# A change to a kernel

A Trainium2 kernel in raw Bass. Each change is traced through the code before it is run; then its result is given, and at the end why.

## The inputs

From the reference program:

~~~python
kernel_name = 'mk_adj_seq_d1_adj_512_87d4fe'
~~~

The reference program's inputs, by name, type and shape:

~~~text
x: float32 [8192, 512]
adj: int32 [8192, 8192]
L0_gnn_W: float32 [512, 64]
L0_gnn_a: float32 [128, 1]
L0_gnn_fc_w: float32 [512, 64]
L0_gnn_fc_b: float32 [512]
L0_gnn_ln1_g: float32 [512]
L0_gnn_ln1_b: float32 [512]
L0_gnn_ln2_g: float32 [512]
L0_gnn_ln2_b: float32 [512]
L0_gnn_fc1_w: float32 [1024, 512]
L0_gnn_fc1_b: float32 [1024]
L0_gnn_fc2_w: float32 [512, 1024]
L0_gnn_fc2_b: float32 [512]
~~~

## The kernel

This version passes the check below. Parts that the changes do not touch are left out, as marked.

~~~python
from contextlib import ExitStack
import numpy as np
import concourse.bass as bass
from concourse import mybir
ALU = mybir.AluOpType
ACT = mybir.ActivationFunctionType
AX_X = mybir.AxisListType.X
RMAX = bass.bass_isa.ReduceOp.max
F32 = mybir.dt.float32
F32R = mybir.dt.float32r
BF16 = mybir.dt.bfloat16
I32 = mybir.dt.int32
P = 128
N = 8192
D = 512
F = D // 8
HID = 2 * D
SLOPE = 0.2
EPS = 1e-5
KT = D // P
HT = HID // P
NT = N // P
BLK = 512
NB = N // BLK
TB = BLK // P
PAIR = 2
NQ = NT // PAIR
RA = 4
RM = 2
SUB = 256
NS = BLK // SUB
TS = SUB // P
GROUP_CHAIN = 2
EPI_CHAIN = 6
MLP_CHAIN = 2
FC1_AT = (0, 1, 3, 4, 5, 7, 8, 9)
GELU_AT = tuple(c + 2 for c in FC1_AT)
SPLIT_AT = tuple(c + 3 for c in FC1_AT)
FC2_AT = tuple(c + 4 for c in FC1_AT)
FC_AT = (5, 7)
X2_AT = (7, 9)
XN_AT = (8, 11)
XT_AT = (9, 12)
HI_AT = (11, 14)
LO_AT = (12, 15)
Y_AT = 15
STORE_AT = 5
# ... lines 48 to 53 stand in the diff
    with ctx:
        def sb(name, shape, dt):
            return ctx.enter_context(nc.sbuf_tensor(name, shape, dt))
        def bank(name):
            return ctx.enter_context(nc.psum_tensor(name, [P, 512], F32))
        def sem(name):
            return ctx.enter_context(nc.semaphore(name))
        wpos = sb("wpos", [P, NT, 2 * F], F32R)
        wneg = sb("wneg", [P, NT, 2 * F], F32R)
        fc1_hi = sb("fc1_hi", [P, KT, HID], F32R)
        fc1_lo = sb("fc1_lo", [P, KT, HID], F32R)
        fc2_hi = sb("fc2_hi", [P, HT, D], F32R)
        fc2_lo = sb("fc2_lo", [P, HT, D], F32R)
        mpos = sb("mpos", [P, RM, PAIR * BLK], F32R)
        mneg = sb("mneg", [P, RM, PAIR * BLK], F32R)
        h2_hi = sb("h2_hi", [P, KT, SUB], F32R)
        h2_lo = sb("h2_lo", [P, KT, SUB], F32R)
        m_hi = sb("m_hi", [P, 2, SUB], F32R)
        m_lo = sb("m_lo", [P, 2, SUB], F32R)
        fcw2 = sb("fcw2", [P, D], F32)
        ident = sb("ident", [P, P], F32)
        ones = sb("ones", [P, P], F32)
        negd = sb("negd", [P, NT], F32)
        den_pos = sb("den_pos", [P, NT, 3], BF16)
# ... lines 78 to 94 stand in the diff
        wh_all = part(26, 16).rearrange("p (t f) -> p t f", t=NT)
        full = part(0, 16).rearrange("p (t f) -> p t f", t=NT)
        sact = part(16, 2)[0:NT, 0:3 * P].rearrange("p (c n) -> p c n", c=3)
        adj_ring = part(0, 16).bitcast(I32).rearrange("p (r n) -> p r n", r=RA)
        sign_ring = part(16, 4).bitcast(BF16).rearrange("p (r n) -> p r n", r=RM)
        s_bc = part(20, 4).rearrange("p (r n) -> p r n", r=2)
        a_bc = part(24, 2)
        c_bc = part(26, 2)
        comb = part(28, 2)
        x2 = [part(30 + 4 * i, 4).rearrange("p (t n) -> p t n", t=TS) for i in range(2)]
        xn = part(38, 2)
        tmp = xn
        gl = part(40, 2).rearrange("p (r n) -> p r n", r=2)
        fcb_bc = part(42, 2)
        tail3 = part(40, 1).bitcast(BF16)[0:3, :]
        bias3 = part(44, 1).bitcast(BF16)
        ones3 = part(45, 1).bitcast(BF16)[:, 0:P]
        small = part(42, 4)
        wsb = small[:, 0:KT * F].rearrange("p (k f) -> p k f", k=KT)
        a2 = sb("a2", [F, 2], F32)
        g1 = sb("g1", [P, KT], F32)
        b1 = sb("b1", [P, KT], F32)
        g2 = sb("g2", [P, KT], F32)
        b2 = sb("b2", [P, KT], F32)
        fc1b = sb("fc1b", [P, HT], F32)
        small = small[:, KT * F:].rearrange("p (a n) -> p a n", n=NT)
        sd = small[:, 0:2, :]
        sac = small[:, 2:5, :]
        cols = small[:, 5:9, :]
        bd = small[:, 9:11, :]
        dmax = sb("dmax", [P, 2], F32)
        warm = sb("warm", [P, 2], F32)
        no_nb = sb("no_nb", [P, TB], F32)
        den1 = sb("den1", [P, TB], F32)
        rden = sb("rden", [P, TB], F32)
# ... lines 130 to 147 stand in the diff
        var1 = sem("var1")
        rstd1 = sem("rstd1")
        xn1 = sem("xn1")
        xt1 = sem("xt1")
        h1 = sem("h1")
        wht_ps = sem("wht_ps")
        wht_sb = sem("wht_sb")
        whj_ps = sem("whj_ps")
        whj_sb = sem("whj_sb")
        dmax_part = sem("dmax_part")
        dmax_all = sem("dmax_all")
        cols_set = sem("cols_set")
        exps_set = sem("exps_set")
        sact_ps = sem("sact_ps")
        sact_sb = sem("sact_sb")
        sac_out = sem("sac_out")
        mean_ps = sem("mean_ps")
        split_chain = sem("split_chain")
# ... lines 166 to 186 left out
        bias_chain = sem("bias_chain")
        bias3_made = sem("bias3_made")
# ... lines 189 to 205 left out
        y_made = sem("y_made")
        out_done = [sem("out_done0"), sem("out_done1")]
        block = ctx.enter_context(nc.Block())
        CONSTS = 10
        def has_store(ib, half):
            return not isinstance(ib, int) or 0 <= 2 * ib - 4 + half < 2 * NB - 2
        def blocks(eng, emit):
            emit(0, 0, True, ((False, False), (False, False)))
            emit(1, 1, True, ((False, True), (True, True)))
            with eng.Fori(1, NB // 2) as bi:
                emit(bi * 2, 0, True, ((True, True), (True, True)))
                emit(bi * 2 + 1, 1, True, ((True, True), (True, True)))
            emit(NB, 0, False, ((True, True), (True, True)))
# ... lines 219 to 226 stand in the diff
                             (g1[:, :], ln1_g), (b1[:, :], ln1_b), (g2[:, :], ln2_g), (b2[:, :], ln2_b),
                             (fc1b[:, :], fc1_b),
# ... lines 229 to 235 stand in the diff
                    sp.wait_ge(xin_free, g + 1)
                    sp.dma_start(xin[par], xg[bass.ds(g, 1)].rearrange("g p t n -> (g p) t n")
                                 ).then_inc(xin_in[par], 16)
            sp.wait_ge(sact_sb, 3)
            for c in range(3):
# ... lines 241 to 252 stand in the diff
                    n = 2 * ib - 3 + half
                    if attn:
                        sp.wait_ge(adj_free, ib * NQ + (q + 1))
# ... lines 256 to 261 stand in the diff
                            sp.dma_start(dst, sac_dram[k:k + 1, bass.ds(ib * BLK, BLK)]
                                         .broadcast_to([P, BLK])).then_inc(ac_in, 16)
                        sp.wait_ge(s_free, ib + 1)
                        nxt = (ib + 1) % NB
                        sp.dma_start(s_bc[:, 1 - par, :], sac_dram[0:1, bass.ds(nxt * BLK, BLK)]
                                     .broadcast_to([P, BLK])).then_inc(s_in[1 - par], 16)
                    odd = half % 2
                    if c == STORE_AT and has_store(ib, half):
                        sp.wait_ge(y_made, n * TS + TS)
                        sp.sem_inc(carrier, 1)
                        sp.dma_start(os_[bass.ds(n - 1, 1)].rearrange("n p t d -> (n p) t d"), x2[odd]
                                     ).then_inc(out_done[odd], 16)
                    if c == LOAD_AT and front:
                        if has_store(ib, half):
                            sp.wait_ge(out_done[odd], (ib - 1) * 16)
                            sp.sem_inc(carrier, 1)
                        sp.dma_start(x2[odd], xs[bass.ds(n + 1, 1)].rearrange("n p t d -> (n p) t d")
                                     ).then_inc(x_in[odd], 16)
            blocks(sp, block_sp)
            for n in range(2 * NB - 2, 2 * NB):
                sp.wait_ge(y_made, n * TS + 2 * TS)
                sp.dma_start(os_[n], x2[n % 2]).then_inc(out_done[n % 2], 16)
            for odd in range(2):
                sp.wait_ge(out_done[odd], NB * 16)
            sp.wait_ge(s_in[0], (NB // 2 + 1) * 16)
        @block.gpsimd
        def _(pool):
            pool.memset(warm[:, :], 0.0).then_inc(consts_set, 1)
# ... lines 290 to 302 stand in the diff
                    n = 2 * ib - 3 + half
# ... lines 304 to 309 stand in the diff
                                                   ).then_inc(xb_made, 1)
                        for t in range(TS):
                            if front and c == X2_AT[t]:
                                pool.wait_ge(var2, n * TS + (TS + t + 1))
                                pool.tensor_tensor(rstd[:, t:t + 1], var_eps[:, t:t + 1],
                                                   minus_half[:, t:t + 1], ALU.pow).then_inc(rstd2, 1)
                        for h in range(HT):
                            if back and c == SPLIT_AT[h]:
                                pool.wait_ge(mhi_made, n * HT + (h + 1))
                                pool.tensor_tensor(m_lo[:, h % 2, :], gl[:, h % 2, :],
                                                   m_hi[:, h % 2, :].bitcast(F32), ALU.subtract
                                                   ).then_inc(m_made, 1)
            blocks(pool, block_pool)
        @block.scalar
        def _(act):
            act.sem_inc(masks, 2 * RM)
            act.sem_inc(whj_sb, 2)
# ... lines 327 to 352 stand in the diff
            act.wait_ge(phase1_done, 1)
            def block_act(ib, par, attn, steps):
                act.activation(warm[:, 1:2], warm[:, 0:1], ACT.Gelu)
                for q in range(NQ):
                    half, c = divmod(q, HALF)
                    back, front = steps[half]
                    n = 2 * ib - 3 + half
                    if attn:
                        act.wait_ge(signed, ib * NQ + (q + 1))
                        act.wait_ge(masks_free, ib * NQ + (q + 1))
                        src = sign_ring[:, q % RM, :]
                        act.activation(mpos[:, q % RM, :], src, ACT.Relu, scale=2.0).then_inc(masks, 1)
                        act.activation(mneg[:, q % RM, :], src, ACT.Relu, scale=-2.0).then_inc(masks, 1)
                    for h in range(HT):
                        if back and c == GELU_AT[h]:
                            act.wait_ge(f_ps, n * HT + (h + 2))
                            act.wait_ge(m_made, n * HT + (h + 1))
                            act.activation(gl[:, h % 2, :], ps_f[h % 2][:, 0:SUB], ACT.Gelu,
                                           bias=fc1_bias[:, h:h + 1]).then_inc(gelu_made, 1)
                    for t in range(TS):
                        if front and c == HI_AT[t]:
                            act.wait_ge(xt2, n * TS + (TS + t + 2))
                            if t == 0:
                                act.wait_ge(f_ps, n * HT + (HT + 1))
                            act.copy(h2_hi[:, :, t * P:(t + 1) * P],
                                     ps_x[:, :].rearrange("p (k n) -> p k n", k=KT)).then_inc(h2hi_made, 1)
            blocks(act, block_act)
        @block.vector
        def _(dve):
            dve.memset(mean_wh[:, :], 0.0).then_inc(consts_set, 1)
            dve.sem_inc(xin_free, 2)
            dve.sem_inc(adj_free, RA)
# ... lines 385 to 431 stand in the diff
            dve.wait_ge(dmax_all, 1)
            dve.tensor_scalar(cols[:, 0, :], sd[:, 1, :], dmax[:, 1:2], None, ALU.subtract).then_inc(cols_set, 1)
            dve.tensor_scalar(cols[:, 1, :], sd[:, 0, :], dmax[:, 1:2], None, ALU.add).then_inc(cols_set, 1)
            dve.tensor_scalar(cols[:, 2, :], sd[:, 0, :], dmax[:, 1:2], 0.0, ALU.add, ALU.min).then_inc(cols_set, 1)
            dve.tensor_scalar(cols[:, 3, :], sd[:, 0, :], dmax[:, 1:2], 0.0, ALU.add, ALU.max).then_inc(cols_set, 1)
            dve.wait_ge(exps_set, 2)
            step = 1
# ... lines 439 to 479 stand in the diff
                return (ib - par) * 8 + 16
            def sign(ib, par, q):
                dve.wait_ge(masks, ib * (2 * NQ) + (2 * q + 2))
                for u in range(PAIR):
                    j = PAIR * q + u
                    ins = dve.tensor_scalar(sign_ring[:, q % RM, u * BLK:(u + 1) * BLK], s_bc[:, par, :],
                                            negd[:, j:j + 1], 0.5, ALU.is_ge, ALU.subtract)
                ins.then_inc(sign_made, 1)
                if q == NQ - 1:
                    dve.wait_ge(sign_made, ib * NQ + NQ)
                    dve.sem_inc(s_free, 1)
            def mask_sign(ib, q):
                k = ib * NQ + q
                dve.wait_ge(sign_made, k + 1)
                dve.wait_ge(adj_in[q % RA], ib * (16 * NQ // RA) + 16 * (q // RA + 1))
                dve.scalar_tensor_tensor(out=sign_ring[:, q % RM, :], in0=adj_ring[:, q % RA, :], scalar=0.0,
                                         in1=sign_ring[:, q % RM, :], op0=ALU.is_gt, op1=ALU.mult
                                         ).then_inc(signed, 1)
                dve.wait_ge(signed, k + 1)
                dve.sem_inc(adj_free, 1)
            def epilogue(ib, q):
                e = ib * EPI_CHAIN
                if q == 0:
# ... lines 503 to 505 left out
                    dve.tensor_tensor(comb, a_bc, ps_pos[:, :], ALU.mult).then_inc(epi_chain, 1)
                    dve.tensor_tensor(tmp, c_bc, ps_neg[:, :], ALU.mult).then_inc(epi_chain, 1)
                    dve.wait_ge(epi_chain, e + 1)
                    h = P // 2
                    dve.tensor_tensor(a_bc[0:h, :], a_bc[0:h, :], ps_den[0:h, :], ALU.mult).then_inc(den_parts, 1)
                    dve.tensor_tensor(a_bc[h:P, :], c_bc[h:P, :], ps_den[h:P, :], ALU.mult).then_inc(den_parts, 1)
                if q == 1:
                    dve.wait_ge(den_parts, ib * 2 + 2)
                    dve.sem_inc(attn_ps_free, 1)
                    dve.wait_ge(epi_chain, e + 2)
                    dve.tensor_tensor(comb, comb, tmp, ALU.add).then_inc(epi_chain, 1)
                if q == 3:
                    dve.wait_ge(den_col, ib + 1)
                    dve.tensor_scalar(no_nb[:, :], ps_x[:, 0:TB], 0.0, None, ALU.is_equal).then_inc(epi_chain, 1)
                    dve.wait_ge(epi_chain, e + 4)
                    dve.tensor_tensor(den1[:, :], no_nb[:, :], ps_x[:, 0:TB], ALU.add).then_inc(epi_chain, 1)
                    dve.wait_ge(epi_chain, e + 5)
                    dve.sem_inc(den_col_read, 1)
                    dve.reciprocal(rden[:, :], den1[:, :]).then_inc(epi_chain, 1)
                if q == 5:
# ... lines 526 to 529 left out
                    dve.scalar_tensor_tensor(out=comb, in0=c_bc, scalar=mean_wh[:, 0:1], in1=comb,
                                             op0=ALU.mult, op1=ALU.add).then_inc(comb_made, 1)
                    dve.wait_ge(comb_made, ib + 1)
                    dve.sem_inc(ac_free, 1)
            def rows_and_stats(n, half, t):
# ... lines 535 to 538 left out
                dve.scalar_tensor_tensor(out=slot, in0=ps_x[:, :], scalar=rden[:, tile:tile + 1], in1=slot,
                                         op0=ALU.mult, op1=ALU.add).then_inc(x2_made, 1)
                dve.wait_ge(x2_made, n * TS + (t + 1))
                dve.bn_stats(stats[:, t, :], slot).then_inc(mlp_chain, 1)
                dve.wait_ge(mlp_chain, c + 1)
                dve.sem_inc(carrier, 1)
                dve.bn_aggr(mv[:, t, :], stats[:, t, :]).then_inc(mlp_chain, 1)
                dve.wait_ge(mlp_chain, c + 2)
                dve.tensor_scalar(var_eps[:, t:t + 1], mv[:, t, 1:2], EPS, None, ALU.add).then_inc(var2, 1)
            def normalise(n, half, t):
                dve.wait_ge(rstd2, n * TS + (t + 1))
                dve.wait_ge(xt2, n * TS + (t + 1))
                dve.tensor_scalar(xn, x2[half][:, t, :], mv[:, t, 0:1], rstd[:, t:t + 1],
                                  ALU.subtract, ALU.mult).then_inc(xn2, 1)
            def low_half(n, t):
                dve.wait_ge(h2hi_made, n * TS + (t + 1))
                cut = slice(t * P, (t + 1) * P)
                dve.tensor_tensor(h2_lo[:, :, cut], ps_x[:, :].rearrange("p (k n) -> p k n", k=KT),
                                  h2_hi[:, :, cut].bitcast(F32), ALU.subtract).then_inc(h2_made, 1)
            def gelu_high(n, h):
                dve.wait_ge(gelu_made, n * HT + (h + 3))
                dve.wait_ge(m_free, n * HT + (h + 1))
                dve.tensor_copy(m_hi[:, h % 2, :], gl[:, h % 2, :]).then_inc(mhi_made, 1)
            def finish_rows(n, half):
                dve.wait_ge(y_ps, n + 1)
                for t in range(TS):
                    slot = x2[1 - half][:, t, :]
                    dve.tensor_tensor(slot, ps_y[t][:, :], slot, ALU.add).then_inc(y_made, 1)
            def block_dve(ib, par, attn, steps):
                if attn:
                    dve.wait_ge(s_in[par], s_loads(ib, par))
                    sign(ib, par, 0)
                for q in range(NQ):
                    half, c = divmod(q, HALF)
                    back, front = steps[half]
                    n = 2 * ib - 3 + half
                    if attn:
# ... lines 576 to 581 stand in the diff
                        if back and c == SPLIT_AT[h]:
                            gelu_high(n, h)
                    for t in range(TS):
                        if front and c == LO_AT[t]:
                            low_half(n + 1, t)
                        if front and c == X2_AT[t]:
                            rows_and_stats(n + 1, half, t)
                        if front and c == XN_AT[t]:
                            normalise(n + 1, half, t)
                    if back and c == Y_AT:
                        finish_rows(n, half)
# ... lines 593 to 641 stand in the diff
                if q == 0:
                    pe.wait_ge(attn_ps_free, ib + 1)
                r = q % RM
                for u in range(PAIR):
                    j = PAIR * q + u
                    cut = slice(u * BLK, (u + 1) * BLK)
                    pe.matmul(ps_pos[:, :], wpos[:, j, :], mpos[:, r, cut], start=(j == 0), stop=(j == NT - 1))
                    pe.matmul(ps_neg[:, :], wneg[:, j, :], mneg[:, r, cut], start=(j == 0), stop=(j == NT - 1))
                for c, (m, dw) in enumerate(((mpos, den_pos), (mneg, den_neg))):
                    for u in range(PAIR):
                        j = PAIR * q + u
                        o = 32 * (2 * c + u)
                        half = m[:, r, u * BLK:(u + 1) * BLK].bitcast(BF16)[:, 1::2]
                        ins = pe.matmul(ps_den[o:o + 3, :], dw[:, j, :], half, start=(q == 0), stop=(q == NQ - 1),
                                        tile_position=(0, o))
                ins.then_inc(masks_free, 1)
                if q == NQ - 1:
                    pe.wait_ge(masks_free, ib * NQ + (NQ + RM))
                    pe.sem_inc(attn_ps, 1)
            def denominators(ib, q):
                if q == 1:
                    pe.wait_ge(den_parts, ib * 2 + 2)
                    for t in range(TB):
                        ins = pe.matmul(ps_x[:, t:t + 1], a_bc[:, t * P:(t + 1) * P], ones[:, 0:1],
                                        start=True, stop=True)
                    ins.then_inc(den_col, 1)
                if q == 3:
                    pe.wait_ge(den_col_read, ib + 1)
                    pe.matmul(ps_x[:, :], ones[:, :], a_bc, start=True, stop=True).then_inc(den_sum, 1)
            def fc(ib, n, half, t):
# ... lines 672 to 676 left out
                if half == NS - 1 and t == TS - 1:
                    pe.wait_ge(fc_ps, n * TS + TS)
                    pe.sem_inc(comb_free, 1)
            def transpose_rows(n, t):
# ... lines 681 to 684 left out
                for k in range(KT):
                    ins = pe.transpose(ps_x[:, k * P:(k + 1) * P], xn[:, k * P:(k + 1) * P], ident[:, :])
                ins.then_inc(xt2, 1)
            def fc1(n, h):
                if h == 0:
                    pe.wait_ge(h2_made, n * TS + (TS + 1))
                pe.wait_ge(gelu_made, n * HT + (h + 1))
                cut = slice(h * P, (h + 1) * P)
                i = 0
                for wt, v in ((fc1_hi, h2_hi), (fc1_lo, h2_hi), (fc1_hi, h2_lo)):
                    for k in range(KT):
                        ins = pe.matmul(ps_f[h % 2][:, 0:SUB], wt[:, k, cut], v[:, k, :],
# ... lines 697 to 705 stand in the diff
                for t in range(TS):
                    cut = slice(t * P, (t + 1) * P)
                    for i, (m, wt) in enumerate(((m_hi, fc2_hi), (m_hi, fc2_lo), (m_lo, fc2_hi))):
                        ins = pe.matmul(ps_y[t][:, :], m[:, h % 2, cut], wt[:, h, :],
                                        start=False, stop=(h == HT - 1 and i == 2))
                ins.then_inc(m_free, 1)
                if h == HT - 1:
# ... lines 713 to 719 stand in the diff
                    back, front = steps[half]
# ... lines 721 to 729 stand in the diff
                        if front and c == XT_AT[t]:
                            transpose_rows(n + 1, t)
                        if front and c == FC_AT[t]:
                            fc(ib - 1, n + 1, half, t)
                    if attn:
                        attention(ib, q)
            blocks(pe, block_pe)
def kernel(**inputs):
    import concourse.bacc as bacc
    from concourse.bass_utils import run_bass_kernel_spmd
    nc = bacc.Bacc("TRN2", target_bir_lowering=False, num_devices=1)
    g = {k.replace("L0_gnn_", ""): np.asarray(v) for k, v in inputs.items()}
    adj = g["adj"].reshape(NB, BLK, NQ, PAIR, P).transpose(0, 2, 4, 3, 1).reshape(NB, NQ, P, PAIR * BLK)
    def columns(v):
        return v.reshape(-1, P).T
    arrays = {
        "x": g["x"], "adj_tiles": adj, "w": g["W"], "a": g["a"].reshape(2, F).T,
        "fc_wt": g["fc_w"].T, "fc_b": g["fc_b"].reshape(1, D),
        "ln1_g": columns(g["ln1_g"]), "ln1_b": columns(g["ln1_b"]),
        "ln2_g": columns(g["ln2_g"]), "ln2_b": columns(g["ln2_b"]),
        "fc1_wt": g["fc1_w"].T, "fc1_b": columns(g["fc1_b"]),
        "fc2_wt": g["fc2_w"].T, "fc2_b": g["fc2_b"].reshape(1, D),
# ... lines 752 to 756 left out
    out = nc.dram_tensor("out", (N, D), F32, kind="ExternalOutput").ap()
# ... lines 758 to 760 left out
~~~

## The check

Each version is built for the chip and then run in the instruction-level simulator with its race detector on. The run must end, and the outputs must be finite and agree with the reference within bounds. A version can fail by a data race, a semaphore race, a deadlock, NaN or inf, wrong values, a read of memory that it has not written, or a refusal by the build. The simulator fills memory that was never written with NaN and refuses most reads of bytes that still belong to an earlier tile.

## Change 1, to the kernel above

~~~diff
--- before.py
+++ after.py
@@ -48,6 +48,12 @@
 LOAD_AT = 6
 BIAS_AT = 6
 HALF = NQ // NS
+BIAS_MM_AT = 5
+FC1_PREP_AT = 7
+STAGE2_AT = 15
+FC2_PREP_AT = 16
+ROWS_AT = 24
+BIAS3_AT = 26
 def gat_layer(nc, x, adj_tiles, w, a, fc_wt, fc_b, ln1_g, ln1_b, ln2_g, ln2_b,
               fc1_wt, fc1_b, fc2_wt, fc2_b, ident_in, out):
     ctx = ExitStack()
@@ -78,17 +84,19 @@
         den_neg = sb("den_neg", [P, NT, 3], BF16)
         mean_wh = sb("mean_wh", [P, 1], F32)
         fc1_bias = sb("fc1_bias", [P, HT], F32)
-        stats = sb("stats", [P, TB, 6], F32)
-        mv = sb("mv", [P, TB, 2], F32)
+        stats_2 = sb("stats_2", [P, 2, TB, 6], F32)
+        mv_2 = sb("mv_2", [P, 2, TB, 2], F32)
+        rstd_2 = sb("rstd_2", [P, 2, TB], F32)
+        stats, mv, rstd = stats_2[:, 0], mv_2[:, 0], rstd_2[:, 0]
         var_eps = sb("var_eps", [P, TB], F32)
         minus_half = sb("minus_half", [P, TB], F32)
-        rstd = sb("rstd", [P, TB], F32)
         KIB = 256
         arena = sb("arena", [P, 46 * KIB], F32)
         def part(start, kib):
             return arena[:, start * KIB:(start + kib) * KIB]
-        stage1 = part(0, 16).rearrange("p (k n) -> p k n", k=KT)
-        stage2 = part(16, 16).rearrange("p (k n) -> p k n", k=HT)
+        stage = part(28, 16)
+        stage1 = stage.rearrange("p (k n) -> p k n", k=KT)
+        stage2 = stage.rearrange("p (k n) -> p k n", k=HT)
         xin = [part(8 * i, 8).rearrange("p (t n) -> p t n", t=TB) for i in range(2)]
         ht = part(16, 8).rearrange("p (k n) -> p k n", k=KT)
         wht = part(24, 2)
@@ -130,18 +138,24 @@
         sac_dram = nc.dram_tensor("sac_dram", (3, N), F32, kind="Internal").ap()
         banks = [bank(f"bank{i}") for i in range(8)]
         ps_t = banks[0:4]
-        ps_wht, ps_whj, ps_sd, ps_misc = banks[4:8]
+        ps_wht = banks[4:6]
+        ps_whj, ps_misc = banks[6:8]
+        ps_sd = ps_whj[:, TB * F:]
         ps_pos, ps_neg, ps_den, ps_x = banks[0:4]
         ps_f = banks[4:6]
         ps_y = banks[6:8]
         consts_in = sem("consts_in")
-        stage_in = [sem("stage1_in"), sem("stage2_in")]
+        stage1_in = sem("stage1_in")
+        stage2_in = sem("stage2_in")
+        stage1_read = sem("stage1_read")
+        stage2_read = sem("stage2_read")
+        hi_copied = sem("hi_copied")
+        full_made = sem("full_made")
         rows_in = sem("rows_in")
         carrier = sem("carrier")
         consts_set = sem("consts_set")
         prep_chain = sem("prep_chain")
         bias_mm = sem("bias_mm")
-        prep_done = sem("prep_done")
         xin_in = [sem("xin_in0"), sem("xin_in1")]
         xin_free = sem("xin_free")
         group_chain = sem("group_chain")
@@ -219,8 +233,6 @@
             emit(NB + 1, 1, False, ((True, False), (False, False)))
         @block.sync
         def _(sp):
-            sp.dma_start(stage1, fc1_wt.rearrange("(k p) n -> p k n", p=P)).then_inc(stage_in[0], 16)
-            sp.dma_start(stage2, fc2_wt.rearrange("(k p) n -> p k n", p=P)).then_inc(stage_in[1], 16)
             for dst, src in ((ident[:, :], ident_in),
                              (wsb, w.rearrange("(k p) n -> p k n", p=P)),
                              (a2[:, :], a),
@@ -229,7 +241,6 @@
                              (fcw2[0:F, :], fc_wt), (fcw2[F:P, :], fc_wt)):
                 sp.dma_start(dst, src).then_inc(consts_in, 16)
             xg = x.rearrange("(g t p) n -> g p t n", t=TB, p=P)
-            sp.wait_ge(prep_done, 1)
             with sp.Fori(0, NB // 2) as gi:
                 for par in range(2):
                     g = gi * 2 + par
@@ -241,12 +252,11 @@
                 sp.dma_start(sac_dram[c].rearrange("(t p) -> t p", p=P), sact[:, c, :]).then_inc(sac_out, 16)
             sp.wait_ge(sac_out, 48)
             sp.wait_ge(phase1_done, 1)
-            sp.dma_start(fcb_bc, fc_b.broadcast_to([P, D])).then_inc(rows_in, 16)
-            sp.dma_start(xn[0:3, :], fc2_b.broadcast_to([3, D])).then_inc(rows_in, 16)
             sp.dma_start(s_bc[:, 0, :], sac_dram[0:1, 0:BLK].broadcast_to([P, BLK])).then_inc(s_in[0], 16)
             xs = x.rearrange("(n t p) d -> n p t d", t=TS, p=P)
             os_ = out.rearrange("(n t p) d -> n p t d", t=TS, p=P)
             def block_sp(ib, par, attn, steps):
+                first = isinstance(ib, int) and ib == 0
                 for q in range(NQ):
                     half, c = divmod(q, HALF)
                     back, front = steps[half]
@@ -256,6 +266,15 @@
                         sp.dma_start(adj_ring[:, q % RA, :],
                                      adj_tiles[bass.ds(ib, 1), q].rearrange("b p n -> (b p) n")
                                      ).then_inc(adj_in[q % RA], 16)
+                    if first and q == 1:
+                        sp.dma_start(stage1, fc1_wt.rearrange("(k p) n -> p k n", p=P)).then_inc(stage1_in, 16)
+                    if first and q == STAGE2_AT:
+                        sp.wait_ge(stage1_read, 1)
+                        sp.dma_start(stage2, fc2_wt.rearrange("(k p) n -> p k n", p=P)).then_inc(stage2_in, 16)
+                    if first and q == ROWS_AT:
+                        sp.wait_ge(stage2_read, 1)
+                        sp.dma_start(fcb_bc, fc_b.broadcast_to([P, D])).then_inc(rows_in, 16)
+                        sp.dma_start(xn[0:3, :], fc2_b.broadcast_to([3, D])).then_inc(rows_in, 16)
                     if attn and q == 3 * HALF // 4:
                         sp.wait_ge(ac_free, ib + 1)
                         for k, dst in ((1, a_bc), (2, c_bc)):
@@ -290,13 +309,14 @@
             pool.memset(ones[:, :], 1.0).then_inc(consts_set, 1)
             pool.memset(minus_half[:, :], -0.5).then_inc(consts_set, 1)
             pool.wait_ge(consts_set, 4)
-            with pool.Fori(0, NB) as g:
-                pool.wait_ge(var1, g + 1)
-                pool.tensor_tensor(rstd[:, :], var_eps[:, :], minus_half[:, :], ALU.pow).then_inc(rstd1, 1)
+            with pool.Fori(0, NB // 2) as gi:
+                for par in range(2):
+                    pool.wait_ge(var1, gi * 2 + (par + 1))
+                    pool.tensor_tensor(rstd_2[:, par, :], var_eps[:, :], minus_half[:, :], ALU.pow
+                                       ).then_inc(rstd1, 1)
             pool.wait_ge(dmax_part, 1)
             pool.partition_all_reduce(dmax[:, 1:2], dmax[:, 0:1], P, RMAX).then_inc(dmax_all, 1)
             pool.wait_ge(phase1_done, 1)
-            pool.wait_ge(rows_in, 32)
             def block_pool(ib, par, attn, steps):
                 for half in range(NS):
                     back, front = steps[half]
@@ -304,6 +324,8 @@
                     odd = half % 2
                     for c in range(HALF):
                         if front and c == BIAS_AT:
+                            if isinstance(ib, int) and ib == 1:
+                                pool.wait_ge(rows_in, 32)
                             pool.wait_ge(x_in[odd], ib * 16)
                             for t in range(TS):
                                 pool.tensor_tensor(x2[odd][:, t, :], x2[odd][:, t, :], fcb_bc, ALU.add
@@ -327,26 +349,30 @@
             act.sem_inc(gelu_made, 2)
             act.wait_ge(consts_in, 16 * CONSTS)
             act.wait_ge(consts_set, 4)
-            with act.Fori(0, NB) as g:
-                for k in range(KT):
-                    act.wait_ge(xt1, g * KT + (k + 1))
-                    if k == 0:
-                        act.wait_ge(wht_ps, g + 1)
-                    act.activation(ht[:, k, :], ps_t[k][:, :], ACT.Identity, bias=b1[:, k:k + 1],
-                                   scale=g1[:, k:k + 1]).then_inc(h1, 1)
-                act.wait_ge(wht_ps, g + 2)
-                act.copy(wht[0:F, :], ps_wht[0:F, :]).then_inc(wht_sb, 1)
-                act.wait_ge(whj_ps, g + 1)
-                act.copy(wh_all[:, bass.ds(g * TB, TB), :],
-                         ps_whj[:, 0:TB * F].rearrange("p (t f) -> p t f", t=TB)).then_inc(whj_sb, 1)
-                act.copy(sd[:, :, bass.ds(g * TB, TB)],
-                         ps_sd[:, 0:2 * TB].rearrange("p (t c) -> p c t", c=2)).then_inc(whj_sb, 1)
+            with act.Fori(0, NB // 2) as gi:
+                for par in range(2):
+                    g = gi * 2 + par
+                    for k in range(KT):
+                        act.wait_ge(xt1, g * KT + (k + 1))
+                        act.activation(ht[:, k, :], ps_t[k][:, :], ACT.Identity, bias=b1[:, k:k + 1],
+                                       scale=g1[:, k:k + 1]).then_inc(h1, 1)
+                    act.wait_ge(wht_ps, g + 1)
+                    act.wait_ge(whj_ps, g + 1)
+                    act.copy(wht[0:F, :], ps_wht[par][0:F, :]).then_inc(wht_sb, 1)
+                    act.wait_ge(whj_ps, g + 2)
+                    act.copy(wh_all[:, bass.ds(g * TB, TB), :],
+                             ps_whj[:, 0:TB * F].rearrange("p (t f) -> p t f", t=TB)).then_inc(whj_sb, 1)
+                    act.copy(sd[:, :, bass.ds(g * TB, TB)],
+                             ps_sd[:, 0:2 * TB].rearrange("p (t c) -> p c t", c=2)).then_inc(whj_sb, 1)
             act.wait_ge(cols_set, 4)
             act.activation(bd[:, 0, :], cols[:, 0, :], ACT.Exp).then_inc(exps_set, 1)
             act.activation(bd[:, 1, :], cols[:, 0, :], ACT.Exp, scale=SLOPE).then_inc(exps_set, 1)
             act.activation(sac[:, 1, :], cols[:, 2, :], ACT.Exp, scale=1 - SLOPE).then_inc(exps_set, 1)
             act.activation(sac[:, 2, :], cols[:, 3, :], ACT.Exp, scale=SLOPE - 1).then_inc(exps_set, 1)
             act.copy(sac[:, 0, :], sd[:, 0, :]).then_inc(exps_set, 1)
+            for c, wdst in ((0, wpos), (1, wneg)):
+                act.wait_ge(full_made, c + 1)
+                act.copy(wdst[:, :, 0:F], full).then_inc(hi_copied, 1)
             act.wait_ge(sact_ps, 1)
             for c in range(3):
                 act.copy(sact[:, c, :], ps_misc[0:NT, c * P:(c + 1) * P]).then_inc(sact_sb, 1)
@@ -385,47 +411,39 @@
             dve.sem_inc(ac_free, 1)
             dve.sem_inc(s_free, 1)
             dve.sem_inc(m_made, 2)
+            dve.sem_inc(rstd1, 1)
             dve.sem_inc(attn_ps_free, 1)
             dve.sem_inc(y_made, TS)
             dve.sem_inc(h2_made, 1)
-            dve.wait_ge(consts_in, 16 * CONSTS)
-            dve.wait_ge(stage_in[0], 16)
-            dve.wait_ge(bias_mm, 1)
-            dve.tensor_tensor(fc1_bias[:, :], ps_misc[:, 0:HT], fc1b[:, :], ALU.add).then_inc(prep_chain, 1)
-            for k in range(KT):
-                dve.tensor_scalar(stage1[:, k, :], stage1[:, k, :], g2[:, k:k + 1], None, ALU.mult
-                                  ).then_inc(prep_chain, 1)
-            dve.wait_ge(prep_chain, 5)
-            dve.tensor_copy(fc1_hi[:, :, :], stage1).then_inc(prep_chain, 1)
-            dve.wait_ge(stage_in[1], 16)
-            dve.tensor_copy(fc2_hi[:, :, :], stage2).then_inc(prep_chain, 1)
-            dve.wait_ge(prep_chain, 7)
-            dve.tensor_tensor(fc1_lo[:, :, :], stage1, fc1_hi[:, :, :].bitcast(F32), ALU.subtract
-                              ).then_inc(prep_chain, 1)
-            dve.tensor_tensor(fc2_lo[:, :, :], stage2, fc2_hi[:, :, :].bitcast(F32), ALU.subtract
-                              ).then_inc(prep_chain, 1)
-            dve.wait_ge(prep_chain, 9)
-            dve.sem_inc(prep_done, 1)
-            with dve.Fori(0, NB // 2) as gi:
-                for par in range(2):
-                    g = gi * 2 + par
-                    base = g * GROUP_CHAIN
-                    dve.wait_ge(xin_in[par], gi * 16 + 16)
-                    for t in range(TB):
-                        ins = dve.bn_stats(stats[:, t, :], xin[par][:, t, :])
-                    ins.then_inc(group_chain, 1)
-                    dve.wait_ge(group_chain, base + 1)
-                    dve.sem_inc(carrier, 1)
-                    for t in range(TB):
-                        ins = dve.bn_aggr(mv[:, t, :], stats[:, t, :])
-                    ins.then_inc(group_chain, 1)
-                    dve.wait_ge(group_chain, base + 2)
-                    dve.tensor_scalar(var_eps[:, :], mv[:, :, 1], EPS, None, ALU.add).then_inc(var1, 1)
-                    dve.wait_ge(rstd1, g + 1)
-                    for t in range(TB):
-                        ins = dve.tensor_scalar(xin[par][:, t, :], xin[par][:, t, :], mv[:, t, 0:1],
-                                                rstd[:, t:t + 1], ALU.subtract, ALU.mult)
-                    ins.then_inc(xn1, 1)
+            def group_stats(g, gi, par):
+                base = g * GROUP_CHAIN
+                dve.wait_ge(xin_in[par], gi * 16 + 16)
+                for t in range(TB):
+                    ins = dve.bn_stats(stats_2[:, par, t, :], xin[par][:, t, :])
+                ins.then_inc(group_chain, 1)
+                dve.wait_ge(group_chain, base + 1)
+                dve.sem_inc(carrier, 1)
+                for t in range(TB):
+                    ins = dve.bn_aggr(mv_2[:, par, t, :], stats_2[:, par, t, :])
+                ins.then_inc(group_chain, 1)
+                dve.wait_ge(group_chain, base + 2)
+                dve.wait_ge(rstd1, g + 1)
+                dve.tensor_scalar(var_eps[:, :], mv_2[:, par, :, 1], EPS, None, ALU.add).then_inc(var1, 1)
+            def group_rows(g, par):
+                dve.wait_ge(rstd1, g + 2)
+                for t in range(TB):
+                    ins = dve.tensor_scalar(xin[par][:, t, :], xin[par][:, t, :], mv_2[:, par, t, 0:1],
+                                            rstd_2[:, par, t:t + 1], ALU.subtract, ALU.mult)
+                ins.then_inc(xn1, 1)
+            group_stats(0, 0, 0)
+            with dve.Fori(0, NB // 2 - 1) as gi:
+                group_stats(gi * 2 + 1, gi, 1)
+                group_rows(gi * 2, 0)
+                group_stats(gi * 2 + 2, gi + 1, 0)
+                group_rows(gi * 2 + 1, 1)
+            group_stats(NB - 1, NB // 2 - 1, 1)
+            group_rows(NB - 2, 0)
+            group_rows(NB - 1, 1)
             dve.wait_ge(whj_sb, 2 * NB + 2)
             dve.tensor_reduce(dmax[:, 0:1], sd[:, 1, :], AX_X, ALU.max).then_inc(dmax_part, 1)
             dve.tensor_scalar(negd[:, :], sd[:, 1, :], -1.0, None, ALU.mult).then_inc(split_chain, 1)
@@ -439,41 +457,66 @@
             for c, wdst, ddst in ((0, wpos, den_pos), (1, wneg, den_neg)):
                 fac = bd[:, c, :]
                 dve.tensor_tensor(full, wh_all, fac.unsqueeze(2).broadcast_to([P, NT, F]), ALU.mult
+                                  ).then_inc(full_made, 1)
+                dve.tensor_copy(ddst[:, :, 0], fac).then_inc(split_chain, 1)
+                step += 1
+                dve.wait_ge(split_chain, step)
+                dve.wait_ge(exps_set, 5)
+                dve.tensor_tensor(cols[:, 0, :], fac, ddst[:, :, 0], ALU.subtract).then_inc(split_chain, 1)
+                step += 1
+                dve.wait_ge(split_chain, step)
+                dve.tensor_copy(ddst[:, :, 1], cols[:, 0, :]).then_inc(split_chain, 1)
+                step += 1
+                dve.wait_ge(split_chain, step)
+                dve.tensor_tensor(ddst[:, :, 2], cols[:, 0, :], ddst[:, :, 1], ALU.subtract).then_inc(split_chain, 1)
+                dve.wait_ge(hi_copied, c + 1)
+                dve.tensor_tensor(wdst[:, :, F:2 * F], full, wdst[:, :, 0:F].bitcast(F32), ALU.subtract
                                   ).then_inc(split_chain, 1)
-                dve.tensor_copy(ddst[:, :, 0], fac).then_inc(split_chain, 1)
                 step += 2
                 dve.wait_ge(split_chain, step)
-                dve.tensor_copy(wdst[:, :, 0:F], full).then_inc(split_chain, 1)
-                dve.wait_ge(exps_set, 5)
-                dve.tensor_tensor(cols[:, 0, :], fac, ddst[:, :, 0], ALU.subtract).then_inc(split_chain, 1)
-                step += 2
-                dve.wait_ge(split_chain, step)
-                dve.tensor_tensor(wdst[:, :, F:2 * F], full, wdst[:, :, 0:F].bitcast(F32), ALU.subtract
-                                  ).then_inc(split_chain, 1)
-                dve.tensor_copy(ddst[:, :, 1], cols[:, 0, :]).then_inc(split_chain, 1)
-                step += 2
-                dve.wait_ge(split_chain, step)
-                dve.tensor_tensor(ddst[:, :, 2], cols[:, 0, :], ddst[:, :, 1], ALU.subtract).then_inc(split_chain, 1)
-                step += 1
             dve.wait_ge(mean_ps, 1)
-            dve.tensor_scalar(mean_wh[0:F, :], ps_wht[0:F, 0:1], 1.0 / N, None, ALU.mult).then_inc(split_chain, 1)
+            dve.tensor_scalar(mean_wh[0:F, :], ps_wht[0][0:F, 0:1], 1.0 / N, None, ALU.mult).then_inc(split_chain, 1)
             dve.memset(ps_den[:, :], 0.0).then_inc(split_chain, 1)
             dve.wait_ge(split_chain, step + 2)
             dve.wait_ge(sac_out, 48)
             dve.sem_inc(phase1_done, 1)
-            dve.wait_ge(rows_in, 32)
-            dve.memset(ones3, 1.0).then_inc(bias_chain, 1)
-            for p3 in range(3):
-                dve.tensor_copy(tail3, xn[0:3, :]).then_inc(bias_chain, 1)
-                dve.wait_ge(bias_chain, 1 + 3 * p3 + 1)
-                if p3 == 0:
-                    dve.tensor_scalar(bias3[0:3, :], tail3, ident[0:3, 0:1], None, ALU.mult).then_inc(bias_chain, 1)
-                else:
-                    dve.scalar_tensor_tensor(out=bias3[0:3, :], in0=tail3, scalar=ident[0:3, p3:p3 + 1],
-                                             in1=bias3[0:3, :], op0=ALU.mult, op1=ALU.add).then_inc(bias_chain, 1)
-                dve.tensor_tensor(xn[0:3, :], xn[0:3, :], tail3, ALU.subtract).then_inc(bias_chain, 1)
-                dve.wait_ge(bias_chain, 1 + 3 * p3 + 3)
-            dve.sem_inc(bias3_made, 1)
+            def prepare(q):
+                if q == FC1_PREP_AT:
+                    dve.wait_ge(bias_mm, 1)
+                    dve.tensor_tensor(fc1_bias[:, :], ps_y[0][:, 0:HT], fc1b[:, :], ALU.add).then_inc(prep_chain, 1)
+                    for k in range(KT):
+                        dve.tensor_scalar(stage1[:, k, :], stage1[:, k, :], g2[:, k:k + 1], None, ALU.mult
+                                          ).then_inc(prep_chain, 1)
+                if q == FC1_PREP_AT + 2:
+                    dve.wait_ge(prep_chain, 5)
+                    dve.tensor_copy(fc1_hi[:, :, :], stage1).then_inc(prep_chain, 1)
+                if q == FC1_PREP_AT + 4:
+                    dve.wait_ge(prep_chain, 6)
+                    dve.tensor_tensor(fc1_lo[:, :, :], stage1, fc1_hi[:, :, :].bitcast(F32), ALU.subtract
+                                      ).then_inc(stage1_read, 1)
+                if q == FC2_PREP_AT:
+                    dve.wait_ge(stage2_in, 16)
+                    dve.tensor_copy(fc2_hi[:, :, :], stage2).then_inc(prep_chain, 1)
+                if q == FC2_PREP_AT + 2:
+                    dve.wait_ge(prep_chain, 7)
+                    dve.tensor_tensor(fc2_lo[:, :, :], stage2, fc2_hi[:, :, :].bitcast(F32), ALU.subtract
+                                      ).then_inc(stage2_read, 1)
+                if q == BIAS3_AT:
+                    dve.wait_ge(rows_in, 32)
+                    dve.memset(ones3, 1.0).then_inc(bias_chain, 1)
+                    for p3 in range(3):
+                        dve.tensor_copy(tail3, xn[0:3, :]).then_inc(bias_chain, 1)
+                        dve.wait_ge(bias_chain, 1 + 3 * p3 + 1)
+                        if p3 == 0:
+                            dve.tensor_scalar(bias3[0:3, :], tail3, ident[0:3, 0:1], None, ALU.mult
+                                              ).then_inc(bias_chain, 1)
+                        else:
+                            dve.scalar_tensor_tensor(out=bias3[0:3, :], in0=tail3, scalar=ident[0:3, p3:p3 + 1],
+                                                     in1=bias3[0:3, :], op0=ALU.mult, op1=ALU.add
+                                                     ).then_inc(bias_chain, 1)
+                        dve.tensor_tensor(xn[0:3, :], xn[0:3, :], tail3, ALU.subtract).then_inc(bias_chain, 1)
+                        dve.wait_ge(bias_chain, 1 + 3 * p3 + 3)
+                    dve.sem_inc(bias3_made, 1)
             def s_loads(ib, par):
                 if isinstance(ib, int):
                     return (ib // 2 + 1) * 16
@@ -576,6 +619,8 @@
                         mask_sign(ib, q)
                         if q + 1 < NQ:
                             sign(ib, par, q + 1)
+                    if isinstance(ib, int) and ib == 0:
+                        prepare(q)
                     if steps[0][1]:
                         epilogue(ib - 1, q)
                     for h in range(HT):
@@ -593,49 +638,56 @@
             blocks(dve, block_dve)
         @block.tensor
         def _(pe):
-            pe.sem_inc(wht_ps, 1)
+            pe.sem_inc(whj_ps, 1)
+            pe.sem_inc(wht_sb, 2)
             pe.sem_inc(masks_free, RM)
             pe.sem_inc(f_ps, 1)
             pe.sem_inc(m_free, 2)
             pe.sem_inc(comb_free, 1)
             pe.sem_inc(xt2, 1)
             pe.wait_ge(consts_in, 16 * CONSTS)
-            pe.wait_ge(stage_in[0], 16)
-            for h in range(HT):
-                for k in range(KT):
-                    ins = pe.matmul(ps_misc[:, h:h + 1], stage1[:, k, h * P:(h + 1) * P], b2[:, k:k + 1],
-                                    start=(k == 0), stop=(k == KT - 1))
-            ins.then_inc(bias_mm, 1)
-            with pe.Fori(0, NB // 2) as gi:
-                for par in range(2):
-                    g = gi * 2 + par
+            def transpose_group(g, par, k):
+                if k == 0:
                     pe.wait_ge(xn1, g + 1)
-                    for k in range(KT):
-                        for t in range(TB):
-                            ins = pe.transpose(ps_t[k][:, t * P:(t + 1) * P], xin[par][:, t, k * P:(k + 1) * P],
-                                               ident[:, :])
-                        ins.then_inc(xt1, 1)
+                for t in range(TB):
+                    ins = pe.transpose(ps_t[k][:, t * P:(t + 1) * P], xin[par][:, t, k * P:(k + 1) * P],
+                                       ident[:, :])
+                ins.then_inc(xt1, 1)
+                if k == KT - 1:
                     pe.wait_ge(xt1, g * KT + KT)
                     pe.sem_inc(xin_free, 1)
-                    for k in range(KT):
-                        pe.wait_ge(h1, g * KT + (k + 1))
-                        ins = pe.matmul(ps_wht[0:F, :], wsb[:, k, :], ht[:, k, :], start=(k == 0), stop=(k == KT - 1))
-                    ins.then_inc(wht_ps, 1)
-                    pe.wait_ge(wht_sb, g + 1)
-                    pe.wait_ge(whj_sb, g * 2 + 2)
-                    for t in range(TB):
-                        pe.matmul(ps_sd[:, 2 * t:2 * t + 2], wht[0:F, t * P:(t + 1) * P], a2[:, :],
-                                  start=True, stop=True)
-                        ins = pe.transpose(ps_whj[:, t * F:(t + 1) * F], wht[0:F, t * P:(t + 1) * P],
-                                           ident[0:F, 0:F])
-                    ins.then_inc(whj_ps, 1)
+            def project(g, par, nxt):
+                pe.wait_ge(wht_sb, g + 1)
+                for k in range(KT):
+                    pe.wait_ge(h1, g * KT + (k + 1))
+                    ins = pe.matmul(ps_wht[par][0:F, :], wsb[:, k, :], ht[:, k, :],
+                                    start=(k == 0), stop=(k == KT - 1))
+                    if k == KT - 1:
+                        ins.then_inc(wht_ps, 1)
+                    if nxt:
+                        transpose_group(g + 1, 1 - par, k)
+                pe.wait_ge(wht_sb, g + 3)
+                pe.wait_ge(whj_sb, g * 2 + 2)
+                for t in range(TB):
+                    pe.matmul(ps_sd[:, 2 * t:2 * t + 2], wht[0:F, t * P:(t + 1) * P], a2[:, :],
+                              start=True, stop=True)
+                    ins = pe.transpose(ps_whj[:, t * F:(t + 1) * F], wht[0:F, t * P:(t + 1) * P],
+                                       ident[0:F, 0:F])
+                ins.then_inc(whj_ps, 1)
+            for k in range(KT):
+                transpose_group(0, 0, k)
+            with pe.Fori(0, NB // 2 - 1) as gi:
+                project(gi * 2, 0, True)
+                project(gi * 2 + 1, 1, True)
+            project(NB - 2, 0, True)
+            project(NB - 1, 1, False)
             pe.wait_ge(exps_set, 5)
             for c in range(3):
                 ins = pe.transpose(ps_misc[0:NT, c * P:(c + 1) * P], sac[:, c, :], ident[:, :])
             ins.then_inc(sact_ps, 1)
             pe.wait_ge(consts_set, 4)
             for t in range(NT):
-                ins = pe.matmul(ps_wht[0:F, 0:1], wh_all[:, t, :], ones[:, 0:1], start=(t == 0), stop=(t == NT - 1))
+                ins = pe.matmul(ps_wht[0][0:F, 0:1], wh_all[:, t, :], ones[:, 0:1], start=(t == 0), stop=(t == NT - 1))
             ins.then_inc(mean_ps, 1)
             def attention(ib, q):
                 pe.wait_ge(masks, ib * (2 * NQ) + (2 * q + 6))
@@ -697,9 +749,11 @@
                                         start=(i == 0), stop=(i == 3 * KT - 1))
                         i += 1
                 ins.then_inc(f_ps, 1)
-            def fc2(n, h):
+            def fc2(ib, n, h):
                 if h == 0:
                     pe.wait_ge(y_made, n * TS + TS)
+                    if isinstance(ib, int) and ib == 1:
+                        pe.wait_ge(bias3_made, 1)
                     for t in range(TS):
                         pe.matmul(ps_y[t][:, :], ones3[0:3, :], bias3[0:3, :], start=True, stop=False)
                 pe.wait_ge(m_made, n * HT + (h + 3))
@@ -713,7 +767,6 @@
                     pe.wait_ge(m_free, n * HT + (HT + 2))
                     pe.sem_inc(y_ps, 1)
             pe.wait_ge(phase1_done, 1)
-            pe.wait_ge(bias3_made, 1)
             def block_pe(ib, par, attn, steps):
                 for q in range(NQ):
                     half, c = divmod(q, HALF)
@@ -721,9 +774,16 @@
                     n = 2 * ib - 3 + half
                     for h in range(HT):
                         if back and c == FC2_AT[h]:
-                            fc2(n, h)
+                            fc2(ib, n, h)
                         if back and c == FC1_AT[h]:
                             fc1(n, h)
+                    if isinstance(ib, int) and ib == 0 and q == BIAS_MM_AT:
+                        pe.wait_ge(stage1_in, 16)
+                        for h in range(HT):
+                            for k in range(KT):
+                                ins = pe.matmul(ps_y[0][:, h:h + 1], stage1[:, k, h * P:(h + 1) * P],
+                                                b2[:, k:k + 1], start=(k == 0), stop=(k == KT - 1))
+                        ins.then_inc(bias_mm, 1)
                     if steps[0][1]:
                         denominators(ib - 1, q)
                     for t in range(TS):
~~~

### Trace

1. Hunks in order.
 - Constants: BIAS_MM_AT=5, FC1_PREP_AT=7, STAGE2_AT=15, FC2_PREP_AT=16, ROWS_AT=24, BIAS3_AT=26.
 - `stats_2`, `mv_2`, `rstd_2` gain a parity axis; `stats, mv, rstd` become views of parity 0.
 - `stage` moves to arena KiB 28–44, shared by stage1 and stage2.
 - Banks: ps_wht = banks 4,5; ps_whj = 6; ps_misc = 7; ps_sd = bank 6 from column TB*F=256.
 - New semaphores: stage1_read, stage2_read, hi_copied, full_made; stage1_in and stage2_in, before in the list `stage_in`, get names of their own.
 - SP: stage and row loads move into block 0. Pool: parity rstd, rows_in moved to ib==1. ACT: parity loop, high-half copies. DVE: pipelined groups, new chain, `prepare`. PE: pipelined groups, bias matmul in block 0, bias3 wait in fc2.

2. Arena overlap of `stage` (28–44): comb 28–30, x2 30–38, xn/tmp 38–40, gl 40–42, fcb_bc 42–44. Phase 1 uses wh_all 26–42, small 42–46. SP loads stage1 in block 0, q=1, after `sp.wait_ge(phase1_done, 1)`. DVE raises phase1_done after `split_chain` step+2 and sac_out 48. Last readers of wh_all: `full` products on DVE, and the mean matmuls on PE, closed by `mean_ps`. Readers of small: wsb by projections, sd by DVE and ACT (exps_set), sac by transposes (sact_ps, sact_sb, sac_out), cols by DVE and ACT (exps_set), bd by DVE. The DVE accesses to sd, cols and bd are covered by split_chain. Closed.

3. Block-0 users of 28–44. Steps for ib=0 are all False, so no epilogue, no fc1, gelu, or rows. Is an x load issued early? `c == LOAD_AT and front` is False in block 0; in block 1 half 1 front is True, odd=1, which follows stage2_read in SP order. a_bc 24–26 and c_bc 26–28 are outside. tail3 at 40 and bias3 at 44, ones3 at 45: tail3 is inside stage, written at q=26 after rows_in, which SP raises after stage2_read. bias3/ones3 lie beyond 44. Does ACT write gl before? Block 0 back is False; block 1 steps are (False,True),(True,True), back only in half 1. Closed.

4. SP queue order in block 0. q=15 waits stage1_read, made by DVE at q=11. DVE at q=11 needs adj_in for tile 11, issued by SP at q=11. Fine: DVE q=11 uses adj 0..11, all issued before q=15. The q=24 wait needs DVE q=18. DVE q=16 waits stage2_in, issued at SP q=15 after stage1_read. DVE q=26 waits rows_in, issued at SP q=24. SP's adj_free waits: with RA=4, SP at q needs adj_free≥q+1, that is, DVE done q−4; SP q=15 needs q=11, consistent. PE at q=5 waits stage1_in issued at q=1, and DVE q=7 waits bias_mm; PE block 0 order places that before attention(0,5), whose predecessors need masks from signs 0..4. DVE reached those. Closed, no cycle.

5. prep_chain counts. fc1_bias 1, four scalings → 5, fc1_hi waits 5 → 6, fc1_lo waits 6. fc2_hi → 7, fc2_lo waits 7. Does scaling stage1 precede PE reads finishing? bias_mm closes it, attached to the last matmul; matmuls complete in order. DVE reads stage1 with g2; stage1_in reaches DVE through bias_mm from PE, which waited 16. fc2_hi needs no fc1 ordering. Bias group in ps_y[0], bank 6: last user is ps_whj/ps_sd, read by ACT (whj_sb 2*NB+2 → DVE → phase1_done → PE). Bank 6 next written by fc2's start=True in block 1 half 1: PE waits `y_made, n*TS+TS` with n=0, already satisfied by the seed, and `bias3_made`; n at ib=1, half=1 is 2−3+1=0, so ib==1 is an int and the wait is met before the first fc2. bias3_made follows the fc1_bias read on DVE, and the mean read of fc1_bias was waited through prep_chain 5. Closed.

6. Are fc1_hi/lo and fc1_bias ready for PE and ACT? fc1 first runs at ib=1 half 1 after `h2_made` ≥ n*TS+TS+1, from DVE low_half in block 1, after DVE's queue. fc1_lo's completion is stage1_read, not waited by DVE; but SP waits it, then stage2_in reaches DVE, and stage2_read → SP → rows_in → DVE → bias3_made → and DVE's later h2_made. Each is chained. fc1_hi and fc1_bias likewise through prep_chain. ACT Gelu waits f_ps from PE. Closed.

7. fcb_bc: Pool at block 1 waits rows_in 32 at BIAS_AT, first front half 1. The original wait was at the queue's start; x2 slots for half 0 front: steps (False,True) means back False, front True if the tuple is (back, front). In block 1 half 0 then front is True, and half 1 both. n=-1, load of n+1=0 into x2[0] at c=6, `has_store(1,0)`: 2−4+0<0, False. Step 3's "half 1" is corrected: front also in half 0; the load is still after SP's q=24 wait. Pool waits at half 0, c=6. Closed.

8. xn rows 0–2 DMA'd at q=24, read through bias3 chain; normalise in block 1 waits rstd2 and is on DVE after bias_chain waits. tmp is written at ib=1 q=0, after bias_chain 10. gl: tail3 reads are waited as well. comb written at block 1 q=0 onto 28–30: stage2's readers closed via stage2_read → rows_in. Closed.

9. Phase 1 Pool/DVE. rstd1 is seeded by 1. group_stats(0): waits rstd1≥1, writes var_eps, var1=1. Pool g=0 waits 1, writes rstd_2[0], rstd1=2. Group 1: waits rstd1≥2, so var_eps is free. group_rows(0) waits 2. Group 2 stats into parity 0 follow group_rows(0), whose mv_2[0]/rstd_2[0] reads: DVE `bn_stats` waits xin_in[0]=32, loaded after xin_free≥3, raised by PE after xn1≥1 and xt1. Rows' reads thus completed. Pool rewriting rstd_2[0] waits var1=3, after that too. Last: rstd1 for 15: 17 = NB+1. Good. Is the seed `dve.sem_inc(rstd1, 1)` racing Pool's increments? Pool's first needs var1=1, which needs the seed wait passed. Closed.

10. xin_free: SP waits g+1 with 2 seeded: g=2 needs 3, one PE release. DVE Fori trip gi=0: stats(1), rows(0), stats(2) needs xin 2, needing PE transposes of group 0 after rows(0): fine. Trip 0 rows(1), trip 1 stats(3), which needs PE transposes of group 1, made inside project(0), which waits h1 from ACT on group 0. No cycle.

11. PE project(0): wht_sb≥1 (seed 2). k=0: h1≥1, matmul, then transpose_group(1): writes ps_t[0], ACT's reader of group 0 closed by h1≥1. For k: h1≥k+1 guards ps_t[k]. `xt1` for group 1 raises. ACT for group 1 writes ht[k] after xt1≥5+k; but ht[k]'s reader matmul k of group 0 precedes the transposes in PE, which complete in order. But ACT group 0 itself must first finish the wht copy: waits wht_ps≥1 and whj_ps≥1 (seed 1), then whj_ps≥2. PE raises wht_ps after k=3 matmul, then transposes group(1,3), waits xt1≥8, wht_sb≥3, seeds 2 + ACT 1 =3. Good.
 wht rewrite for group 1 waits whj_ps≥2: already PE's reads of wht done. ps_wht[par] reuse at group 2 waits wht_sb≥3: copy of group 0 done. ps_whj reuse: whj_sb≥2g+2: group 0 seed 2, group 1 needs 4. Good.

12. ps_sd shares bank 6 with ps_whj. Each matmul start=True clears bank bits, but none accumulates across instructions; the bf16 transpose caveat does not arise in fp32. ACT reads both after whj_ps; PE waits. ps_sd columns 0..7 of 256..511. Closed.

13. PSUM after phase 1: ps_misc bank 7 sact transposes; ps_wht[0] bank 4 mean, old reader closed: mean starts after exps_set 5, after ACT's copies. `wh_all` via ACT exps also. Bank 6/7 later fine. ps_f bank 4 read of mean via split_chain.

14. `full` at 0–16 overlaps xin: written after whj_sb final, fine. full_made=c+1 is awaited by ACT; second c writes full after DVE waits split_chain covering the lo subtraction, and hi_copied 1. Chain count: per c increments: ddst0, cols, ddst1, ddst2, lo = 5; step adds 1+1+1+2=5. The ACT copy itself done by hi_copied. DVE's own lo subtraction reads `full`: hi_copied c+1 implies full_made. Starting step=1 with negd first: waits step=2 at ddst0. Closed. Does ACT deadlock with sact? ACT waits full_made before sact_ps; DVE's production needs exps_set only. sact lies at 16–18, over ht; fine. Cols[0] written after exps_set 5. In c=1, cols[0] rewrite follows the step wait.
 ACT copy of F32R output is a rounding write, as tensor_copy was, read bitcast by DVE.

15. Masks at block 0: ACT's first mpos waits signed; the `sact` DMA reads finish before phase1_done. sign_ring at 16–20 safe. wpos writes reach PE via hi_copied → DVE → phase1_done.

16. Forecast. The riskiest access is stage2's overwrite of stage1 in the shared region, closed by `sp.wait_ge(stage1_read, 1)`; next is `bias3` use, closed by the ib==1 wait in fc2. No fault is found, so a pass is the expected result.

Verdict before the run: it passes the check (chance of passing: 81 in 100).

### Result

The version passed the check.

## Why change 1 passed

A near version failed with a data race:

~~~text
PsumBankConflict: PSUM bank conflict (core 0): Activation READ(bank7) and the earlier PE WRITE(bank7) both use PSUM bank 7, partitions 0-31, and nothing orders them: the earlier instruction is PE instruction #515 and engine Activation is only synchronized with PE instructions through #451.
Prior Instruction I-4971 :  PE Matmult out=[dt.float32@bank7_set+384:[[512, 64], [1, 1]]] in=[dt.float32@ones_set:[[128, 128], [1, 1]], dt.float32@arena_set+10688:[[11776, 128], [1, 64]]] start_tensor_calc=False stop_tensor_calc=True tile_size=(128, 64) tile_position=(0, 0)  update:S[mean_ps]++1
[cut]
~~~

From that version to this one:

~~~diff
--- before.py
+++ after.py
@@ -476,5 +476,5 @@
                 dve.wait_ge(split_chain, step)
             dve.wait_ge(mean_ps, 1)
-            dve.tensor_scalar(mean_wh[0:F, :], ps_misc[0:F, 384:385], 1.0 / N, None, ALU.mult).then_inc(split_chain, 1)
+            dve.tensor_scalar(mean_wh[0:F, :], ps_wht[0][0:F, 0:1], 1.0 / N, None, ALU.mult).then_inc(split_chain, 1)
             dve.memset(ps_den[:, :], 0.0).then_inc(split_chain, 1)
             dve.wait_ge(split_chain, step + 2)
@@ -688,5 +688,5 @@
             pe.wait_ge(consts_set, 4)
             for t in range(NT):
-                ins = pe.matmul(ps_misc[0:F, 384:385], wh_all[:, t, :], ones[:, 0:1], start=(t == 0), stop=(t == NT - 1))
+                ins = pe.matmul(ps_wht[0][0:F, 0:1], wh_all[:, t, :], ones[:, 0:1], start=(t == 0), stop=(t == NT - 1))
             ins.then_inc(mean_ps, 1)
             def attention(ib, q):
~~~

The place where the near version broke is the bank that receives the mean of `wh_all`. After the transposes that end in `ins.then_inc(sact_ps, 1)`, PE goes straight on to 64 mean matmuls (NT = 64), while ACT, whose last wait on PE is `act.wait_ge(sact_ps, 1)`, reads `ps_misc[0:NT, c * P:(c + 1) * P]` in bank 7.

The passing version writes the mean to `ps_wht[0][0:F, 0:1]`, bank 4. That bank's earlier ACT readers are the `wht` copies. The last `project` waits `pe.wait_ge(wht_sb, g + 3)`, which is 18 at g = 15: 2 seeded and 16 copies. PE's `exps_set` wait follows. DVE reads the mean after `mean_ps`, and `phase1_done` comes after that read, before `fc1` reuses bank 4.

The near version put the mean in `ps_misc[0:F, 384:385]`, bank 7. Its message names PE #515, which updates `mean_ps`, against an ACT read synchronized through #451. The gap is 64, so #451 is likely the last sact transpose. The reader is not printed, but the sact copies are the only ACT reads of bank 7 in the code. Column 384 lies outside the columns 0 to 383 that ACT reads, which does not help. The rule, from the message and from the Trainium skill's PSUM page, is that two engines may not use one bank and 32-partition quadrant unordered, whatever the columns.

On a chip. No chip run of this version is shown, and a pass in the simulator leaves that open.

The trace in hindsight. The forecast was right. Step 13 decided it: the mean is in bank 4, the sact transposes in bank 7, and bank 4's old readers end before `exps_set` reaches 5. It did not ask what ACT reads in bank 7 while the mean runs, and step 16 named the `stage` overwrite as riskiest instead.

Step 5: "the mean read of fc1_bias" is false. That instruction writes `fc1_bias` and reads the bias sums in `ps_y[0]`; no mean is involved.

Step 14: "DVE's production needs exps_set only" is false. The second `full` product also comes after `dve.wait_ge(hi_copied, c + 1)` of the first trip. There is still no cycle, since ACT's first copy needs only `full_made` 1.

The half named in steps 3 and 7 is corrected inside step 7. Step 7 also says that Pool's old `rows_in` wait "was at the queue's start"; it stood after `pool.wait_ge(phase1_done, 1)`, just before the blocks. Nothing rests on it.

To carry over. When a change moves a PSUM result to another bank, list every other engine's reads and writes of that bank that may be in flight at the write or at the result's read, disjoint columns included, and find what orders each.
